# Tail of the head-group schedule: filler matmuls on TensorE and a different split of one group's weighted sum

A Trainium2 kernel in Tile, reviewed for correctness before it was run.

## The reference

~~~python
import numpy as np
import jax
import jax.numpy as jnp
def _softmax(x, axis=-1):
    return jax.nn.softmax(x, axis=axis)
def _gelu(x):
    return jax.nn.gelu(x, approximate=True)
def _silu(x):
    return jax.nn.silu(x)
def _sigmoid(x):
    return jax.nn.sigmoid(x)
def _layernorm(x, axis=-1, eps=1e-05):
    m = jnp.mean(x, axis=axis, keepdims=True)
    v = jnp.var(x, axis=axis, keepdims=True)
    return (x - m) / jnp.sqrt(v + eps)
def _scatter_add(tgt, idx, src, axis=0):
    return tgt.at[idx].add(src)
def _segment_sum(src, seg, n):
    return jax.ops.segment_sum(src, seg, n)
kernel_name = 'mk_cond_resid_d1_seqx_r2_6301cc'
def setup_inputs(seed: int=0):
    np.random.seed(seed)
    _w = jnp.asarray
    def _rec_inputs():
        import jax
        import jax.numpy as jnp
        _rk = jax.random.key(seed)
        x = -0.0002928 + 1 * jax.random.normal(jax.random.fold_in(_rk, 1), (8, 512, 512), jnp.float32)
        _lenS = 512 - jax.random.randint(jax.random.fold_in(_rk, 7), (8,), 0, max(1, 512 // 4) + 1, jnp.int32)
        _lenS2 = 512 - jax.random.randint(jax.random.fold_in(_rk, 8), (8,), 0, max(1, 512 // 4) + 1, jnp.int32)
        cond_1024 = 0.0061147 + 1.02565 * jax.random.normal(jax.random.fold_in(_rk, 11), (8, 512), jnp.float32)
        return (x, cond_1024)
    x, cond_1024 = _rec_inputs()
    def _L0_cond_setup():
        import jax, jax.numpy as jnp
        import numpy as np
        D_MODEL = 512
        NUM_HEADS = 16
        HEAD_DIM = D_MODEL // NUM_HEADS
        def _split_heads(t):
            B, S, _ = t.shape
            return t.reshape(B, S, NUM_HEADS, HEAD_DIM).transpose(0, 2, 1, 3)
        key = jax.random.key(seed)
        ks = jax.random.split(key, 8)
        B, S = (4, 512)
        scale = 1.0 / np.sqrt(D_MODEL)
        return {'x': jax.random.normal(ks[0], (B, S, D_MODEL), jnp.float32), 'tokens': jax.random.normal(ks[1], (B, 1, D_MODEL), jnp.float32), 'Wq': jax.random.normal(ks[2], (D_MODEL, D_MODEL), jnp.float32) * scale, 'bq': jnp.zeros((D_MODEL,), jnp.float32), 'Wk': jax.random.normal(ks[3], (D_MODEL, D_MODEL), jnp.float32) * scale, 'bk': jnp.zeros((D_MODEL,), jnp.float32), 'Wv': jax.random.normal(ks[4], (D_MODEL, D_MODEL), jnp.float32) * scale, 'bv': jnp.zeros((D_MODEL,), jnp.float32)}
    _L0_cond_all = _L0_cond_setup()
    _L0_cond_in = {k: v for k, v in _L0_cond_all.items() if k in ('Wq', 'bq', 'Wk', 'bk', 'Wv', 'bv')}
    del _L0_cond_all
    return {'x': x, 'cond_1024': cond_1024, 'L0_cond_Wq': _L0_cond_in['Wq'], 'L0_cond_bq': _L0_cond_in['bq'], 'L0_cond_Wk': _L0_cond_in['Wk'], 'L0_cond_bk': _L0_cond_in['bk'], 'L0_cond_Wv': _L0_cond_in['Wv'], 'L0_cond_bv': _L0_cond_in['bv']}
def reference(x, cond_1024, L0_cond_Wq, L0_cond_bq, L0_cond_Wk, L0_cond_bk, L0_cond_Wv, L0_cond_bv):
    import jax
    import jax.numpy as jnp
    def _L0_cond_ref(x, tokens, Wq, bq, Wk, bk, Wv, bv):
        import jax, jax.numpy as jnp
        import numpy as np
        D_MODEL = 512
        NUM_HEADS = 16
        HEAD_DIM = D_MODEL // NUM_HEADS
        def _split_heads(t):
            B, S, _ = t.shape
            return t.reshape(B, S, NUM_HEADS, HEAD_DIM).transpose(0, 2, 1, 3)
        Q = _split_heads(x @ Wq.T + bq)
        K = _split_heads(x @ Wk.T + bk)
        V = _split_heads(x @ Wv.T + bv)
        tQ = _split_heads(tokens @ Wq.T + bq)
        tK = _split_heads(tokens @ Wk.T + bk)
        cQ = Q + tQ
        cK = K + tK
        scores = jnp.einsum('bhqd,bhkd->bhqk', cQ, cK) / jnp.sqrt(jnp.float32(HEAD_DIM))
        attn = jax.nn.softmax(scores, axis=-1)
        out = jnp.einsum('bhqk,bhkd->bhqd', attn, V)
        B, H, S, hd = out.shape
        return out.transpose(0, 2, 1, 3).reshape(B, S, D_MODEL)
    x = x + _L0_cond_ref(x, cond_1024[:, None, :], L0_cond_Wq, L0_cond_bq, L0_cond_Wk, L0_cond_bk, L0_cond_Wv, L0_cond_bv)
    return x
_drawn_inputs = setup_inputs
def setup_inputs(seed=0):
    import zlib
    import numpy as np
    out = dict(_drawn_inputs(seed))
    spreads = {'L0_cond_bq': (0.0, 0.38), 'L0_cond_bk': (0.0, 0.8), 'L0_cond_bv': (0.0, 0.1)}
    factors = {}
    for name, (base, spread) in spreads.items():
        noise = np.random.default_rng([zlib.crc32(name.encode()), seed]).standard_normal(out[name].shape)
        drawn = base * np.exp(spread * noise) if base else spread * noise
        out[name] = jnp.asarray(drawn.astype(out[name].dtype))
    for name, factor in factors.items():
        out[name] = (out[name] * factor).astype(out[name].dtype)
    return out
~~~

## The kernel before

This version passed the check below.

~~~python
import math
from contextlib import ExitStack
import concourse.bass as bass
import concourse.tile as tile
from concourse import mybir
from concourse.masks import make_identity
from concourse._compat import with_exitstack
F32 = mybir.dt.float32
BF16 = mybir.dt.bfloat16
AF = mybir.ActivationFunctionType
ALU = mybir.AluOpType
AX = mybir.AxisListType
@with_exitstack
def kernel_body(
    ctx: ExitStack,
    tc: tile.TileContext,
    x: bass.AP,
    cond: bass.AP,
    Wq: bass.AP,
    bq: bass.AP,
    Wk: bass.AP,
    bk: bass.AP,
    Wv: bass.AP,
    bv: bass.AP,
    out: bass.AP,
):
    nc = tc.nc
    P = 128
    B, S, D = x.shape
    HD = 32
    H = D // HD
    G = D // P
    HG = P // HD
    NP = HG // 2
    NS = S // P
    NC = D // P
    SCALE = 1.0 / math.sqrt(HD)
    T = B * G
    HS = S // 2
    const = ctx.enter_context(tc.tile_pool(name="const", bufs=1))
    stage = ctx.enter_context(tc.tile_pool(name="stage", bufs=3))
    xp = ctx.enter_context(tc.tile_pool(name="xp", bufs=4))
    xtp = ctx.enter_context(tc.tile_pool(name="xtp", bufs=2))
    qkp = ctx.enter_context(tc.tile_pool(name="qkp", bufs=3))
    ep = ctx.enter_context(tc.tile_pool(name="ep", bufs=13))
    op = ctx.enter_context(tc.tile_pool(name="op", bufs=2))
    ring = ctx.enter_context(tc.tile_pool(name="ring", bufs=1, space=bass.MemoryType.PSUM))
    psum = ring.tile([P, 8, 512], F32, tag="psum", name="psum")
    TURNS = [
        (7, 2, 0, 1, 3, 4, 5, 6),
        (7, 0, 3, 4, 5, 6, 1, 2),
        (3, 0, 4, 5, 1, 2, 6, 7),
        (2, 5, 0, 1, 6, 7, 3, 4),
        (7, 0, 5, 6, 3, 4, 1, 2),
        (3, 0, 4, 5, 1, 2, 6, 7),
        (4, 5, 0, 1, 6, 7, 2, 3),
        (5, 0, 6, 7, 1, 2, 3, 4),
        (2, 5, 6, 7, 3, 4, 0, 1),
        (2, 5, 3, 4, 0, 1, 6, 7),
        (2, 5, 0, 1, 6, 7, 3, 4),
        (2, 5, 6, 7, 3, 4, 0, 1),
        (2, 5, 3, 4, 6, 7, 0, 1),
    ]
    turn = [0]
    def banks(i, n=1):
        j = TURNS[turn[0]][i]
        return psum[:, j, :] if n == 1 else psum[:, j : j + n, :]
    def advance():
        turn[0] = (turn[0] + 1) % 8 if turn[0] < 8 else turn[0] + 1
    count = [0]
    def one():
        count[0] += 1
        return psum[:, (count[0] - 1) % 8, :]
    xs = {}
    def load_x(n):
        if n < B * NS:
            xs[n] = xp.tile([P, D], F32, tag="x", name=f"x_{n}")
            nc.sync.dma_start(xs[n], x[n // NS, n % NS * P : (n % NS + 1) * P, :])
    xr = {}
    def load_residual(t):
        b, g = divmod(t, G)
        xr[t] = op.tile([P, NS, P], F32, tag="xr", name=f"xr_{t}", bufs=3)
        nc.sync.dma_start(
            xr[t], x[b].rearrange("(c p) d -> p c d", p=P)[:, :, g * P : (g + 1) * P]
        )
        bias = bvb[:, g * P : (g + 1) * P].unsqueeze(1).broadcast_to([P, NS, P])
        nc.gpsimd.tensor_tensor(xr[t], xr[t], bias, ALU.add)
    ws = {}
    for n in ("v", "q", "k"):
        ws[n] = stage.tile([P, NC, D], F32, tag="w", name=f"w_{n}")
    def load_w(n, w, queue):
        wv = w.rearrange("(c p) d -> p c d", p=P)
        for c in range(NC):
            queue.dma_start(ws[n][:, c, :], wv[:, c, :])
    cond_sb = const.tile([B, D], F32, tag="cond", name="cond_sb")
    nc.sync.dma_start(cond_sb, cond)
    for n in range(NS):
        load_x(n)
    load_w("q", Wq, nc.scalar)
    load_w("k", Wk, nc.sync)
    bqk = const.tile([P, 2, NC], F32, tag="bqk", name="bqk")
    nc.sync.dma_start(bqk[:, 0, :], bq.rearrange("(c p) -> p c", p=P))
    nc.sync.dma_start(bqk[:, 1, :], bk.rearrange("(c p) -> p c", p=P))
    bvb = const.tile([P, D], F32, tag="bvb", name="bvb")
    nc.sync.dma_start(bvb, bv.rearrange("(o d) -> o d", o=1).broadcast_to([P, D]))
    load_w("v", Wv, nc.sync)
    ident = const.tile([P, P], F32, tag="ident", name="ident")
    make_identity(nc, ident)
    identb = const.tile([P, P], BF16, tag="identb", name="identb")
    nc.vector.tensor_copy(identb, ident)
    ones = const.tile([P, P], F32, tag="ones", name="ones")
    nc.vector.memset(ones, 1.0)
    onesb = const.tile([P, P], BF16, tag="onesb", name="onesb")
    nc.vector.memset(onesb, 1.0)
    split = []
    for i in range(2):
        m = const.tile([P, NS, HG, HD], BF16, tag=f"split{i}", name=f"split{i}")
        nc.vector.memset(m, 0.0)
        split.append(m)
    condT = const.tile([P, NC, HD], F32, tag="condT", name="condT")
    nc.vector.memset(condT, 0.0)
    xc = const.tile([P, 4, 2, HS], F32, tag="xc", name="xc")
    vs = [const.tile([P, NS, D], F32, tag=f"v{i}", name=f"v{i}") for i in range(2)]
    wT = {
        n: const.tile([P, NC, D], F32, tag=f"wT{n}", name=f"wT_{n}") for n in ("q", "k", "v")
    }
    def transpose_w(n, dc, pt):
        for cc in range(NC):
            nc.tensor.transpose(
                pt[:, cc * P : (cc + 1) * P], ws[n][:, dc, cc * P : (cc + 1) * P], ident
            )
        o = wT[n][:, :, dc * P : (dc + 1) * P]
        pv = pt.rearrange("p (c s) -> p c s", c=NC)
        if n == "q":
            if dc % 2:
                nc.vector.tensor_scalar(o, pv, SCALE, None, ALU.mult)
            else:
                nc.scalar.activation(o, pv, AF.Copy, scale=SCALE)
        elif dc % 2:
            nc.vector.tensor_copy(o, pv)
        else:
            nc.scalar.copy(o, pv)
    wc = {}
    def combine_w(n):
        wc[n] = stage.tile([P, 4, 2, HS], F32, tag="w", name=f"wc_{n}")
        if n == "v":
            blk = wT[n].rearrange("p k (two f) -> p k two f", two=2)
            blk = [[blk[:, j * 2 : j * 2 + 2, i, :] for j in range(2)] for i in range(2)]
            to = [wc[n][:, i, :, :] for i in range(4)]
        else:
            blk = wT[n].rearrange("p k (u two f) -> p k u two f", u=2, two=2)
            blk = [[blk[:, j * 2 : j * 2 + 2, :, i, :] for j in range(2)] for i in range(2)]
            to = [wc[n][:, i, :, :].rearrange("p k (u f) -> p k u f", u=2) for i in range(4)]
        nc.gpsimd.tensor_tensor(to[0], blk[1][0], blk[1][1], ALU.add)
        nc.gpsimd.tensor_tensor(to[1], to[0], blk[0][0], ALU.subtract)
        nc.gpsimd.tensor_tensor(to[2], blk[0][0], blk[1][0], ALU.subtract)
        nc.gpsimd.tensor_tensor(to[3], blk[0][1], to[1], ALU.subtract)
    xT = {}
    def transpose_x(n, pt, leaves=nc.vector.tensor_copy):
        b, sc = divmod(n, NS)
        if b >= B:
            return
        if sc == 0:
            xT[b] = xtp.tile([P, NC, S], F32, tag="xT", name=f"xT_{b}")
        for cc in range(NC):
            nc.tensor.transpose(
                pt[:, cc * P : (cc + 1) * P], xs[n][:, cc * P : (cc + 1) * P], ident
            )
        leaves(xT[b][:, :, sc * P : (sc + 1) * P], pt.rearrange("p (c s) -> p c s", c=NC))
        load_x(n + NS)
    def combine_x(b, half):
        if b >= B:
            return
        blk = [[xT[b][:, i * 2 : i * 2 + 2, j * HS : (j + 1) * HS] for j in range(2)] for i in range(2)]
        to = [xc[:, i, :, :] for i in range(4)]
        if half == 0:
            nc.vector.tensor_tensor(to[2], blk[1][1], blk[0][1], ALU.subtract)
            nc.vector.tensor_tensor(to[1], to[2], blk[0][0], ALU.add)
        else:
            nc.vector.tensor_tensor(to[0], blk[0][1], blk[0][0], ALU.subtract)
            nc.vector.tensor_tensor(to[3], blk[1][0], to[1], ALU.subtract)
    qkT = {}
    pairs = {}
    def pair_of(t, n):
        if (n, t // 2) not in pairs:
            pairs[n, t // 2] = qkp.tile([P, 2, S], F32, tag=n, name=f"{n}T_{t // 2}")
        return pairs[n, t // 2]
    def project_qk_part(t, n, cc, pt):
        b, g = divmod(t, G)
        nc.tensor.matmul(
            pt,
            wT[n][:, cc, g * P : (g + 1) * P],
            xT[b][:, cc, :],
            start=(cc == 0),
            stop=(cc == NC - 1),
        )
    def project_qk_end(t, n, pt):
        b, g = divmod(t, G)
        o = pair_of(t, n)[:, t % 2, :]
        add = tok[:, "qk".index(n), g, b : b + 1]
        if n == "q":
            nc.vector.tensor_scalar(o, pt, add, None, ALU.add)
        else:
            nc.scalar.activation(o, pt, AF.Identity, bias=add)
        qkT[n, t] = o
    def project_qk(t, n, pt):
        for cc in range(NC):
            project_qk_part(t, n, cc, pt)
        project_qk_end(t, n, pt)
    def project_v(n, pt):
        b, sc = divmod(n, NS)
        for cc in range(NC):
            nc.tensor.matmul(
                pt,
                xT[b][:, cc, sc * P : (sc + 1) * P],
                wT["v"][:, cc, :],
                start=(cc == 0),
                stop=(cc == NC - 1),
            )
        nc.vector.tensor_copy(vs[b % 2][:, sc, :], pt)
    MADE_OF = [("11", "11"), ("12", "21"), (3, "22"), ("22", 3), (0, 0), (1, 1), (2, 2)]
    def block_of_w(n, i, u, kc):
        f = MADE_OF[i - 1][0]
        if n == "v":
            at = slice(0, HS) if f != "22" else slice(HS, D)
            if isinstance(f, int):
                return wc[n][:, f, kc, :]
        else:
            g = u * 2 + (f == "22")
            at = slice(g * P, (g + 1) * P)
            if isinstance(f, int):
                return wc[n][:, f, kc, u * P : (u + 1) * P]
        return wT[n][:, kc + 2 * (f != "11"), at]
    def block_of_x(b, i, kc, at):
        f = MADE_OF[i - 1][1]
        if isinstance(f, int):
            return xc[:, f, kc, at]
        off = HS * (f == "22")
        return xT[b][:, kc + 2 * (f != "11"), at.start + off : at.stop + off]
    def product(n, b, u, i, pt, kcs=(0, 1), cols=None):
        for kc in kcs:
            w = block_of_w(n, i, u, kc)
            if n == "v":
                xb = block_of_x(b, i, kc, slice(u * P, (u + 1) * P))
                nc.tensor.matmul(pt, xb, w, start=(kc == kcs[0]), stop=(kc == kcs[-1]))
            else:
                xb = block_of_x(b, i, kc, cols or slice(0, HS))
                nc.tensor.matmul(pt, w, xb, start=(kc == kcs[0]), stop=(kc == kcs[-1]))
    def twice(a):
        return a.unsqueeze(1).broadcast_to([P, 2, HS])
    def halves(a):
        return a.rearrange("p (h s) -> p h s", h=2)
    def parts_of(n, b, u):
        if n == "v":
            v = vs[b % 2]
            return v[:, u::2, :HS], v[:, u + 2, :HS], v[:, u::2, HS:], v[:, u + 2, HS:]
        o = pair_of(b * G + u * 2, n)
        return halves(o[:, 0, :]), o[:, 0, HS:], halves(o[:, 1, :]), o[:, 1, HS:]
    def plus(n, b, u, g, o, pt, rest):
        if n == "v":
            nc.vector.tensor_tensor(o, pt, rest, ALU.add)
        else:
            add = tok[:, "qk".index(n), u * 2 + g, b : b + 1]
            nc.vector.scalar_tensor_tensor(o, pt, add, rest, ALU.add, ALU.add)
    def first_products(n, b, u, dens, small, at):
        one_, two_ = banks(0), banks(at)
        c1, c12, c2, c22 = parts_of(n, b, u)
        m1 = c2[:, 0, :]
        product(n, b, u, 1, one_[:, :HS])
        nc.scalar.copy(m1, one_[:, :HS])
        dens()
        small()
        product(n, b, u, 6, two_[:, :HS])
        w = P if n == "k" else HS
        product(n, b, u, 2, two_[:, HS : HS + w], (0,), slice(0, w))
        product(n, b, u, 7, one_[:, HS:])
        nc.vector.tensor_tensor(c12, two_[:, :HS], m1, ALU.add)
        nc.vector.tensor_tensor(c1[:, 0, :w], two_[:, HS : HS + w], m1[:, :w], ALU.add)
        if w < HS:
            nc.gpsimd.tensor_copy(c1[:, 0, w:], m1[:, w:])
        plus(n, b, u, 1, c22, one_[:, HS:], c12)
    def other_products(n, b, u, dens, small, at):
        dens()
        one_, two_ = banks(at[0]), banks(at[1])
        product(n, b, u, 4, one_[:, :HS])
        product(n, b, u, 5, one_[:, HS:])
        small()
        if n == "k":
            product(n, b, u, 2, two_[:, :P], (1,), slice(0, P))
            product(n, b, u, 2, two_[:, P:HS], (1, 0), slice(P, HS))
        else:
            product(n, b, u, 2, two_[:, :HS], (1,))
        product(n, b, u, 3, two_[:, HS:])
        c1, c12, c2, c22 = parts_of(n, b, u)
        nc.vector.tensor_tensor(c12, one_[:, HS:], c12, ALU.add)
        nc.vector.tensor_tensor(c2, halves(one_), twice(c22), ALU.add)
        plus(n, b, u, 0, c1, halves(two_), c1)
        if n != "v":
            for g in range(2):
                qkT[n, b * G + u * 2 + g] = pair_of(b * G + u * 2, n)[:, g, :]
    def project_pair(n, b, r, dens, small, at):
        if b >= B:
            dens()
            small()
        else:
            (first_products, other_products)[r % 2](n, b, r // 2, dens, small, at)
    nmax = {}
    sums = {}
    def open_max(t):
        if t not in nmax:
            nmax[t] = op.tile([P, NS, HG, 1], F32, tag="nmax", name=f"nmax_{t}", bufs=3)
            sums[t] = op.tile([P, NS, HG, 1], F32, tag="sums", name=f"sums_{t}", bufs=3)
    def row_max(t, qc, prs=range(NP)):
        if t >= T:
            return
        open_max(t)
        for j in range(HG):
            row_scores(t, qc, j, banks(HG + j))
        for pr in prs:
            row_max_of(t, qc, pr, banks(HG + pr * 2, 2))
    def row_scores(t, qc, j, pt):
        r = slice(j * HD, (j + 1) * HD)
        nc.tensor.matmul(
            pt,
            qkT["q", t][r, qc * P : (qc + 1) * P],
            qkT["k", t][r, :],
            start=True,
            stop=True,
        )
    def row_max_of(t, qc, pr, pt):
        nc.vector.tensor_reduce(
            nmax[t][:, qc, pr * 2 : pr * 2 + 2, 0], pt, AX.X, ALU.max, negate=True
        )
    def row_max_pair(t, qc, pr, at=2):
        open_max(t)
        for i in range(2):
            row_scores(t, qc, pr * 2 + i, banks(at + i))
        row_max_of(t, qc, pr, banks(at, 2))
    def row_max_pairs(t, of, late=()):
        open_max(t)
        for k, (qc, pr) in enumerate(of):
            for i in range(2):
                row_scores(t, qc, pr * 2 + i, banks(HG + k * 2 + i))
        row_max_of(t, *of[0], banks(HG, 2))
        for f in late:
            f()
        row_max_of(t, *of[1], banks(HG + 2, 2))
    def denominators(t, qc, prs=range(NP)):
        if t >= T - 1:
            return
        for j in [pr * 2 + i for pr in prs for i in range(2)]:
            dead = op.tile([P, S], F32, tag="dead", name=f"dead_{t}_{qc}_{j}")
            nc.scalar.activation(
                dead,
                banks(HG + j),
                AF.Exp,
                bias=nmax[t][:, qc, j, :],
                accum_out=sums[t][:, qc, j, :],
            )
    def split_max(t):
        if t >= T:
            return
        m, sp = nmax[t], split[t % 2]
        rest = op.tile([P, NS, HG, 1], F32, tag="rest", name=f"rest_{t}")
        nc.gpsimd.tensor_copy(sp[:, :, :, 0:1], m)
        nc.gpsimd.tensor_tensor(rest, m, sp[:, :, :, 0:1], ALU.subtract)
        nc.gpsimd.tensor_copy(sp[:, :, :, 1:2], rest)
        nc.gpsimd.tensor_tensor(sp[:, :, :, 2:3], rest, sp[:, :, :, 1:2], ALU.subtract)
    maxT = {}
    def transpose_max(t, bank, copy=nc.vector.tensor_copy):
        if t >= T:
            return
        pt = bank.bitcast(BF16)
        for qc in range(NS):
            nc.tensor.transpose(
                pt[:, qc * P : (qc + 1) * P],
                split[t % 2][:, qc, :, :].rearrange("p h e -> p (h e)"),
                identb,
            )
        maxT[t] = op.tile([P, S], BF16, tag="maxT", name=f"maxT_{t}")
        copy(maxT[t], pt[:, :S])
    es = {}
    def exponentials(t, kc, at=None):
        bank = [psum[:, i, :] for i in at] if at else [banks(i) for i in range(HG)]
        for j in range(HG):
            r = slice(j * HD, j * HD + 3)
            nc.tensor.matmul(bank[j], onesb[r, :], maxT[t][r, :], start=True, stop=False)
        for j in range(HG):
            r = slice(j * HD, (j + 1) * HD)
            nc.tensor.matmul(
                bank[j],
                qkT["k", t][r, kc * P : (kc + 1) * P],
                qkT["q", t][r, :],
                start=False,
                stop=True,
            )
        for pr in range(NP):
            e = ep.tile([P, 2, S], F32, tag="e", name=f"e_{t}_{kc}_{pr}")
            es[t, kc, pr] = e
            if pr == 0 or at:
                for i in range(2):
                    nc.scalar.activation(e[:, i, :], bank[pr * 2 + i], AF.Exp)
            else:
                nc.scalar.activation(e, banks(2, 2), AF.Exp)
    def times_v(t, kc, pt, chunks=range(NS)):
        b, g = divmod(t, G)
        for j in range(HG):
            nc.tensor.matmul(
                pt[j * HD : (j + 1) * HD, :],
                vs[b % 2][:, kc, (g * HG + j) * HD : (g * HG + j + 1) * HD],
                es[t, kc, j // 2][:, j % 2, :],
                start=(kc == chunks[0]),
                stop=(kc == chunks[-1]),
            )
    def times_ones(of, pt, start):
        for j in range(HG):
            nc.tensor.matmul(
                pt[j * HD : (j + 1) * HD, :],
                ones[:, :HD],
                of[j // 2][:, j % 2, :],
                start=start,
                stop=not start,
            )
    oT = {}
    def leave(t, pt):
        oT[t] = op.tile([P, S], F32, tag="oT", name=f"oT_{t}")
        nc.vector.tensor_copy(oT[t], pt)
    def weighted(t, pt):
        for kc in range(NS):
            times_v(t, kc, pt)
        leave(t, pt)
    def untranspose(o, pt):
        for qc in range(NS):
            nc.tensor.transpose(
                pt[:, qc * P : (qc + 1) * P], o[:, qc * P : (qc + 1) * P], ident
            )
    res = {}
    recs = {}
    def invert(t, den):
        recs[t] = op.tile([P, NS, HG, 1], F32, tag="rec", name=f"rec_{t}")
        nc.vector.reciprocal(recs[t], den)
    def divide(t, pt):
        res[t] = op.tile([P, NS, P], F32, tag="res", name=f"res_{t}")
        nc.vector.tensor_tensor(
            res[t].rearrange("p c (h e) -> p c h e", h=HG),
            pt.rearrange("p (c h e) -> p c h e", c=NS, h=HG),
            recs[t].broadcast_to([P, NS, HG, HD]),
            ALU.mult,
        )
    def finish(t):
        b, g = divmod(t, G)
        y = res.pop(t)
        last = nc.vector if t == T - 2 else nc.gpsimd
        last.tensor_tensor(y, y, xr.pop(t), ALU.add)
        nc.sync.dma_start(
            out[b].rearrange("(c p) d -> p c d", p=P)[:, :, g * P : (g + 1) * P], y
        )
    tok = const.tile([P, 2, NC, B], F32, tag="tok", name="tok")
    part = {}
    def condition(n, pt):
        for cc in range(NC):
            nc.tensor.matmul(pt[cc * HD : (cc + 1) * HD, :], condT[:, cc, :], wT[n][:, cc, :])
        part[n] = const.tile([P, D], F32, tag=f"part{n}", name=f"part_{n}")
        nc.scalar.copy(part[n], pt)
    def condition_end(n, pt):
        i = "qk".index(n)
        untranspose(part[n], pt)
        sum4 = const.tile([P, NC, B], F32, tag=f"sum4{n}", name=f"sum4_{n}")
        nc.vector.tensor_reduce(
            sum4,
            pt.rearrange("p (d c e) -> p d e c", d=NC, c=NC)[:, :, 0:B, :],
            AX.X,
            ALU.add,
        )
        if n == "q":
            nc.vector.tensor_scalar(bqk[:, 0, :], bqk[:, 0, :], SCALE, None, ALU.mult)
        b1 = bqk[:, i, :].unsqueeze(2).broadcast_to([P, NC, B])
        nc.vector.tensor_tensor(sum4, sum4, b1, ALU.add)
        nc.vector.tensor_tensor(tok[:, i], sum4, b1, ALU.add)
    ctx.enter_context(
        tc.manual_schedule(
            engines={
                mybir.EngineType.PE,
                mybir.EngineType.Activation,
                mybir.EngineType.DVE,
                mybir.EngineType.Pool,
            }
        )
    )
    warm = one()
    for _ in range(28):
        nc.tensor.matmul(warm[:, :P], onesb, onesb, start=True, stop=True)
    for c in range(NS):
        transpose_x(c, one())
        transpose_w("q", c, one())
        if c == 1:
            pc = one()
            for cc in range(NC):
                nc.tensor.transpose(
                    pc[:, cc * B : (cc + 1) * B], cond_sb[:, cc * P : (cc + 1) * P], ident[:B, :B]
                )
            nc.vector.tensor_copy(
                condT[:, :, 0:B], pc[:, : NC * B].rearrange("p (c b) -> p c b", b=B)
            )
    pq = one()
    for cc in range(NC):
        project_qk_part(0, "q", cc, pq)
    condition("q", one())
    for c in range(NC):
        transpose_w("k", c, one())
    condition_end("q", one())
    project_qk_end(0, "q", pq)
    condition("k", one())
    pk = one()
    for cc in range(NC):
        project_qk_part(0, "k", cc, pk)
        if cc == 1:
            condition_end("k", one())
    project_qk_end(0, "k", pk)
    transpose_w("v", 0, one())
    transpose_w("v", 1, one())
    turn[0] = 3
    def nothing():
        pass
    def burst_of_maxima(t, qc):
        row_max(t, qc)
        if qc == NS - 1:
            split_max(t)
        denominators(t, qc)
    burst_of_maxima(0, 0)
    project_qk(1, "q", banks(1))
    advance()
    burst_of_maxima(0, 1)
    project_qk(1, "k", banks(1))
    advance()
    burst_of_maxima(0, 2)
    transpose_w("v", 2, banks(0))
    transpose_w("v", 3, banks(1))
    transpose_x(NS, banks(2))
    project_qk(2, "q", banks(3))
    advance()
    burst_of_maxima(0, 3)
    for n in ("v", "q", "k"):
        combine_w(n)
    transpose_x(NS + 1, banks(0))
    project_v(0, banks(3))
    transpose_x(NS + 2, banks(1))
    project_qk(2, "k", banks(2))
    advance()
    burst_of_maxima(1, 0)
    project_v(1, banks(3))
    transpose_max(0, banks(1))
    transpose_x(NS + 3, banks(2))
    project_qk(3, "q", banks(0))
    load_residual(0)
    advance()
    half1, half2 = range(NS // 2), range(NS // 2, NS)
    parts = {}
    def first_half(t, pt):
        for kc in half1:
            times_v(t, kc, pt, half1)
        if not parts:
            parts["all"] = stage.tile([P, NC, D], F32, tag="w", name="parts")
        parts[t] = parts["all"][:, t % NC, :]
        nc.vector.tensor_copy(parts[t], pt)
    def second_half(t, pt):
        for kc in half2:
            times_v(t, kc, pt, half2)
        oT[t] = op.tile([P, S], F32, tag="oT", name=f"oT_{t}")
        nc.vector.tensor_tensor(oT[t], pt, parts[t], ALU.add)
        invert(t, sums[t])
    def output(t, pt):
        untranspose(oT[t], pt)
        divide(t, pt)
        finish(t)
    for t in range(T - 3):
        b, r = divmod(t, G)
        exponentials(t, 0)
        row_max(t + 1, 1)
        qk_of = ((t - 1) // G + 1, (t - 1) % G)
        dens = lambda: denominators(t + 1, 1)
        if r % 2:
            turn_x = lambda: transpose_x(t + NS + 3, banks(1), nc.vector.tensor_copy)
            project_pair("q", *qk_of, dens, turn_x, 3)
        else:
            transpose_x(t + NS + 3, banks(0), nc.scalar.copy)
            if t:
                project_pair("q", *qk_of, dens, nothing, (1, 3))
            else:
                dens()
                project_qk(3, "k", banks(1))
        advance()
        exponentials(t, 1)
        row_max(t + 1, 2)
        denominators(t + 1, 2)
        if t:
            invert(t - 1, sums[t - 1])
            weighted(t - 1, banks(0))
        else:
            project_v(2, banks(0))
        if r < 2:
            combine_x(b + 1, r)
        advance()
        exponentials(t, 2)
        row_max(t + 1, 3)
        split_max(t + 1)
        dens = lambda: denominators(t + 1, 3)
        if r % 2:
            project_pair("k", *qk_of, dens, lambda: output(t - 1, banks(1)), 3)
        elif t:
            project_pair("k", *qk_of, dens, nothing, (0, 2))
        else:
            dens()
            project_v(3, banks(0))
        load_residual(t + 1)
        advance()
        exponentials(t, 3)
        row_max(t + 2, 0)
        if t == T - 4:
            transpose_max(t + 1, banks(0), nc.scalar.copy)
            denominators(t + 2, 0)
            output(t - 1, banks(1))
            first_half(t, banks(3))
            break
        dens = lambda: denominators(t + 2, 0)
        def small():
            transpose_max(t + 1, banks(1))
            if t and r % 2 == 0:
                output(t - 1, banks(2))
        project_pair("v", b + 1, r, dens, small, (0, 2) if r % 2 else 3)
        advance()
    t = T - 3
    turn[0] = 8
    exponentials(t, 0)
    row_max(t + 1, 1)
    denominators(t + 1, 1)
    second_half(t - 1, banks(0))
    row_max_pair(t + 2, 0, 0)
    advance()
    exponentials(t, 1)
    row_max(t + 1, 2)
    denominators(t + 1, 2)
    output(t - 1, banks(0))
    row_max_pair(t + 2, 0, 1)
    advance()
    exponentials(t, 2)
    row_max(t + 1, 3)
    split_max(t + 1)
    denominators(t + 1, 3)
    first_half(t, banks(0))
    row_max_pair(t + 2, 1, 0)
    load_residual(t + 1)
    advance()
    exponentials(t, 3)
    row_max_pairs(
        t + 2, [(1, 1), (2, 0)], [lambda: transpose_max(t + 1, banks(0))]
    )
    load_residual(t + 2)
    advance()
    t = T - 2
    pv, pd = banks(0), banks(1)
    exponentials(t, 0)
    row_max_pairs(t + 1, [(2, 1), (3, 0)])
    second_half(t - 1, pd)
    exponentials(t, 1, (3, 4, 6, 7))
    row_max_pair(t + 1, 3, 1, HG + 2)
    split_max(t + 1)
    times_v(t, 0, pv)
    output(t - 1, pd)
    exponentials(t, 2, (3, 4, 0, 1))
    times_v(t, 1, pv)
    transpose_max(t + 1, pd)
    exponentials(t, 3, (6, 7, 3, 4))
    times_v(t, 2, pv)
    exponentials(t + 1, 0, (0, 1, 6, 7))
    times_v(t, 3, pv)
    leave(t, pv)
    invert(t, sums[t])
    t += 1
    exponentials(t, 1, (3, 4, 0, 1))
    untranspose(oT[t - 1], pd)
    divide(t - 1, pd)
    times_v(t, 0, pv)
    acc2 = stage.tile([P, NC, D], F32, tag="w", name="acc")
    acc = [acc2[:, pr * 2 : pr * 2 + 2, :] for pr in range(NP)]
    for pr in range(NP):
        nc.vector.tensor_tensor(acc[pr], es[t, 0, pr], es[t, 1, pr], ALU.add)
    exponentials(t, 2, (6, 7, 3, 4))
    times_v(t, 1, pv)
    for pr in range(NP):
        nc.vector.tensor_tensor(acc[pr], acc[pr], es[t, 2, pr], ALU.add)
    finish(t - 1)
    exponentials(t, 3, (0, 1, 6, 7))
    times_v(t, 2, pv)
    times_ones(acc, pd, True)
    times_ones([es[t, 3, pr] for pr in range(NP)], pd, False)
    times_v(t, 3, pv)
    den = stage.tile([P, NC, D], F32, tag="w", name="den")[:, 0, :]
    nc.scalar.copy(den, pd)
    oT[t] = op.tile([P, S], F32, tag="oT", name=f"oT_{t}")
    two = [slice(0, HS), slice(HS, S)]
    nc.vector.tensor_copy(oT[t][:, two[0]], pv[:, two[0]])
    nc.scalar.copy(oT[t][:, two[1]], pv[:, two[1]])
    pi, po = psum[:, 3, :], [psum[:, 4, :], psum[:, 6, :]]
    untranspose(den, pi)
    recs[t] = op.tile([P, NS, HG, 1], F32, tag="rec", name=f"rec_{t}")
    nc.vector.reciprocal(
        recs[t], pi.rearrange("p (c h e) -> p c h e", c=NS, h=HG)[:, :, :, 0:1]
    )
    res[t] = op.tile([P, NS, P], F32, tag="res", name=f"res_{t}")
    b, g = divmod(t, G)
    for i in range(2):
        cs = slice(i * 2, i * 2 + 2)
        for qc in (i * 2, i * 2 + 1):
            nc.tensor.transpose(
                po[i][:, qc * P : (qc + 1) * P], oT[t][:, qc * P : (qc + 1) * P], ident
            )
        nc.vector.tensor_tensor(
            res[t][:, cs].rearrange("p c (h e) -> p c h e", h=HG),
            po[i][:, two[i]].rearrange("p (c h e) -> p c h e", c=2, h=HG),
            recs[t][:, cs].broadcast_to([P, 2, HG, HD]),
            ALU.mult,
        )
        last = (nc.gpsimd, nc.vector)[i]
        last.tensor_tensor(res[t][:, cs], res[t][:, cs], xr[t][:, cs], ALU.add)
        (nc.sync, nc.scalar)[i].dma_start(
            out[b].rearrange("(c p) d -> p c d", p=P)[:, cs, g * P : (g + 1) * P], res[t][:, cs]
        )
_INS = [
    "x", "cond_1024", "L0_cond_Wq", "L0_cond_bq", "L0_cond_Wk", "L0_cond_bk", "L0_cond_Wv",
    "L0_cond_bv",
]
_OUTS = [((8, 512, 512), "float32")]
def kernel(**inputs):
    import numpy as _np
    import concourse.bacc as _bacc
    import concourse.tile as _tile
    from concourse import mybir as _mybir
    from concourse.bass_utils import run_bass_kernel_spmd as _run
    nc = _bacc.Bacc("TRN2", target_bir_lowering=False, num_devices=1)
    arrays, args = {}, []
    for name in _INS:
        a = _np.ascontiguousarray(inputs[name])
        arrays[f"in_{name}_dram"] = a
        args.append(nc.dram_tensor(f"in_{name}_dram", a.shape, _mybir.dt.from_np(a.dtype), kind="ExternalInput").ap())
    for i, (shape, dtype) in enumerate(_OUTS):
        dt = _mybir.dt.from_np(_np.dtype(dtype))
        args.append(nc.dram_tensor(f"out_{i}_dram", shape, dt, kind="ExternalOutput").ap())
    with _tile.TileContext(nc) as tc:
        kernel_body(tc, *args)
    r = _run(nc, [arrays], core_ids=[0])
    got = tuple(r.results[0][f"out_{i}_dram"] for i in range(len(_OUTS)))
    return got[0]
~~~

## The change

In the last groups TensorE waits for exponentials and row maxima, and idle gaps let its clock gate fall back to half rate. The change issues small bf16 matmuls of ones into a bank that is free at that point, so the array stays busy through two of the gaps. It also moves one more key chunk of group T-3's weighted sum into the early part, so that three chunks are summed in `first_half` and only the last is left for `second_half`. Both helpers now take the list of chunks, with the old halves as defaults.

~~~diff
--- before.py
+++ after.py
@@ -555,18 +555,18 @@
     load_residual(0)
     advance()
     half1, half2 = range(NS // 2), range(NS // 2, NS)
     parts = {}
-    def first_half(t, pt):
-        for kc in half1:
-            times_v(t, kc, pt, half1)
+    def first_half(t, pt, of=half1):
+        for kc in of:
+            times_v(t, kc, pt, of)
         if not parts:
             parts["all"] = stage.tile([P, NC, D], F32, tag="w", name="parts")
         parts[t] = parts["all"][:, t % NC, :]
         nc.vector.tensor_copy(parts[t], pt)
-    def second_half(t, pt):
-        for kc in half2:
-            times_v(t, kc, pt, half2)
+    def second_half(t, pt, of=half2):
+        for kc in of:
+            times_v(t, kc, pt, of)
         oT[t] = op.tile([P, S], F32, tag="oT", name=f"oT_{t}")
         nc.vector.tensor_tensor(oT[t], pt, parts[t], ALU.add)
         invert(t, sums[t])
     def output(t, pt):
@@ -630,25 +630,30 @@
         project_pair("v", b + 1, r, dens, small, (0, 2) if r % 2 else 3)
         advance()
     t = T - 3
     turn[0] = 8
+    def keep_busy(n):
+        for _ in range(n):
+            nc.tensor.matmul(banks(1)[:, :P], onesb[HD : 2 * HD, :], onesb[HD : 2 * HD, :], start=True, stop=True)
     exponentials(t, 0)
     row_max(t + 1, 1)
     denominators(t + 1, 1)
     second_half(t - 1, banks(0))
     row_max_pair(t + 2, 0, 0)
+    keep_busy(6)
     advance()
     exponentials(t, 1)
     row_max(t + 1, 2)
     denominators(t + 1, 2)
     output(t - 1, banks(0))
     row_max_pair(t + 2, 0, 1)
+    keep_busy(16)
     advance()
     exponentials(t, 2)
     row_max(t + 1, 3)
     split_max(t + 1)
     denominators(t + 1, 3)
-    first_half(t, banks(0))
+    first_half(t, banks(0), range(NS - 1))
     row_max_pair(t + 2, 1, 0)
     load_residual(t + 1)
     advance()
     exponentials(t, 3)
@@ -660,9 +665,9 @@
     t = T - 2
     pv, pd = banks(0), banks(1)
     exponentials(t, 0)
     row_max_pairs(t + 1, [(2, 1), (3, 0)])
-    second_half(t - 1, pd)
+    second_half(t - 1, pd, [NS - 1])
     exponentials(t, 1, (3, 4, 6, 7))
     row_max_pair(t + 1, 3, 1, HG + 2)
     split_max(t + 1)
     times_v(t, 0, pv)
~~~

## The check

The check is the build for the chip, then a run in the instruction-level simulator with its race detector on. The run must end, and the outputs must be finite and agree with the reference within bounds. The ways it can end:

A. it passes
B. a data race: two accesses to the same memory (SBUF, PSUM or DRAM) that nothing orders, a PSUM bank conflict among them
C. a semaphore race: a wait that different increments can meet, or an increment or clear that is not ordered with a wait and can change what the wait sees
D. deadlock or hang: instructions wait on each other for ever, whether the build finds the cycle, the simulator stops, or the run times out
E. NaN or inf turns up in an output or on the way
F. wrong values: finite, but they differ from the reference by more than the check allows
G. a read of memory that was never written or still holds another tile's data, or an access out of bounds
H. the build refuses the kernel: no space, an operand or instruction that the hardware rules do not allow, or a check of the builder such as low-precision accumulation
I. the chip stops the program with an error

## The review, before the run

The sizes are T = 32 and NS = HG = NC = 4, so the edited section starts at t = 29, with TURNS rows 8 to 12.

**1. The bank under `keep_busy`.** This is the riskiest place.
- Row 8 is (2, 5, 6, 7, 3, 4, 0, 1), so `banks(1)` is bank 5. In that turn only `exponentials(29, 0)` uses bank 5, for j = 1.
- The other users of row 8 are `row_max` and `denominators` on 3, 4, 0, 1, `second_half(28)` on 2, and `row_max_pair` on 6, 7.
- Row 9 is (2, 5, 3, 4, 0, 1, 6, 7), and bank 5 again belongs to j = 1 alone. `output` has 2, `row_max_pair` has 3, 4, and the maxima have 0, 1, 6, 7.
- ScalarE reads bank 5 in `nc.scalar.activation(e[:, i, :], bank[pr * 2 + i], AF.Exp)`, traced before the fillers. Tile sees the overlap on `psum` and makes the first filler wait for that read.
- `banks` reads `turn[0]` at the call, and both calls stand before `advance()`.

**2. Two TensorE writers of one bank.** The Trainium skill's PSUM page says writes from different row tiles into one bank and quadrant collide.
- The fillers use `onesb[HD : 2 * HD, :]`, partitions 32 to 63, which is row tile 1.
- The next writer of bank 5 is j = 1 in `exponentials(29, 1)` and then in `exponentials(29, 2)`. Its rows are 32 to 34 and then 32 to 63, the same row tile, so the writes land in issue order.
- Rows 9 and 10 both keep bank 5 at index 1.
- Neighbouring `row_scores` in other row tiles write other banks.

**3. Filler results and written-bits.**
- Each filler has `start=True, stop=True` and writes a finite 32.0 that nothing reads.
- The following group opens with `start=True, stop=False` over all 512 columns, clearing the bits and overwriting. The earlier group was closed with `stop=True`, so no open sum is damaged.

**4. Filler operands.** lhsT and rhs are both [32, 128] bf16 from partition 32, and the output is [128, 128] fp32 within one bank. `exponentials` already uses `onesb` at this row position, and the warm-up uses bf16 ones. `onesb` is fully set by memset.

**5. Split of the weighted sum.**
- `first_half(t, banks(0), range(NS - 1))` sums chunks 0, 1, 2. `start` is at kc = 0 and `stop` at kc = 2.
- `second_half(t - 1, pd, [NS - 1])` runs once t is 30, so it is group 29, chunk 3, with start and stop both true. Each chunk counts once.
- Group 28 keeps the defaults {0, 1} and {2, 3}.
- `parts` uses rows 0 and 1 for groups 28 and 29, so there is no overwrite.

**6. Reads of `es[29, 2, *]`.** `exponentials(t, 2)` is traced before this `first_half`, so the tiles exist and PE waits on ScalarE. Bank 2 was the j = 0 score bank of that turn, and its ScalarE read comes first. The DVE copy to `parts[29]` then precedes reuse of bank 2 in `exponentials(29, 3)`.

**7. Slots of tag "e", 13 buffers.**
- The fullest point is unchanged: 8 tiles of group 27 plus 4 of group 28 make 12.
- Counting from e_28_0_0, the 14th allocation needs the first release. `exponentials(30, 2)` begins with the 21st and needs the 8th and 9th, the last tile of group 28 and the first of 29.
- The two tiles of (29, 2) are now released earlier, so no allocation waits longer.
- Tags "w", "nmax", "sums", "oT" and "rec" keep their order.

**8. Deadlock.** The compute engines keep program order. Every new wait points backward in the trace: a filler to an earlier ScalarE read, and chunk 2 to an earlier exponential. No cycle can form.

**9. Numerics.** Only the grouping of an fp32 sum changes. The denominators in `sums[29]` are untouched.

The place that deserves least trust is the row-tile match between the fillers and the next writer of bank 5. It holds in both turns.

A 95%, B 2%, C 0.3%, D 0.7%, E 0.3%, F 0.5%, G 0.4%, H 0.6%, I 0.2%

Forecast: A.

## The result

The version passed the check. It also gave the right result on a Trainium2 chip.

## An earlier try

An earlier version of this change failed with a data race:

~~~text
PsumBankConflict: PSUM bank conflict (core 0): PE WRITE(psum_79) and the earlier PE WRITE(psum_79) both use PSUM bank 5, partitions 0-31, and nothing orders them: the earlier instruction is PE instruction #3642 and engine PE is only synchronized with PE instructions through #3628. PSUM collision: two Tensor Engine matmuls from different row tiles (stationary operands at SBUF partitions 0 and 32, tiling mode 32x128) write the same PSUM bank quadrant (partitions 0-127 and 0-127) without ordering. The PE array runs different row tiles of one tiling mode concurrently; on trn2 this is NRT error 1004 (PSUM_COLLISION) at 4 or more fp32 columns per matmul and silently wrong sums at 1-2 columns. Order the two with a semaphore wait, or put them on different banks. (neuron-cc's scheduler fences such pairs, in a pass concourse does not run; Tile serializes the accesses to each PSUM bank.)
Prior Instruction I-6075 :  PE Matmult out=[dt.float32@psum_79_set+2560:[[4096, 128], [1, 128]]] in=[dt.bfloat16@onesb_119_set:[[128, 32], [1, 128]], dt.bfloat16@onesb_119_set:[[128, 32], [1, 128]]] start_tensor_calc=True stop_tensor_calc=True tile_size=(32, 128) tile_position=(0, 0) ldweights=False 
[cut]
~~~

From that version to this one:

~~~diff
--- before.py
+++ after.py
@@ -633,7 +633,7 @@
     turn[0] = 8
     def keep_busy(n):
         for _ in range(n):
-            nc.tensor.matmul(banks(1)[:, :P], onesb[:HD, :], onesb[:HD, :], start=True, stop=True)
+            nc.tensor.matmul(banks(1)[:, :P], onesb[HD : 2 * HD, :], onesb[HD : 2 * HD, :], start=True, stop=True)
     exponentials(t, 0)
     row_max(t + 1, 1)
     denominators(t + 1, 1)
~~~

## Why

**Bank 5, where the earlier try failed.** `keep_busy` writes `banks(1)`, which is bank 5 in rows 8 and 9 of `TURNS`. The tool message agrees: the prior instruction's output starts at `psum_79_set+2560`, and 2560 / 512 fp32 = bank 5.

Before the fillers, bank 5 held the j = 1 scores of `exponentials(t, 0)` or `exponentials(t, 1)`. ScalarE reads them in `nc.scalar.activation(e[:, i, :], bank[pr * 2 + i], AF.Exp)`, and a filler that overwrites the bank has to wait for that read.

After the fillers nothing reads the bank before it is written again. The next writer is again TensorE, the j = 1 matmuls of the following `exponentials`, so no other engine's read separates the two. The message says so: PE "is only synchronized with PE instructions through #3628", while the earlier write is #3642. Only the PE array's own order remains, and for the checker that does not hold between different row tiles of one tiling mode that write the same bank quadrant.

In the earlier try the fillers took `onesb[:HD, :]`, at `tile_position=(0, 0)`, and the message names stationary operands at partitions 0 and 32. The j = 1 writer starts at partition 32 in both of its matmuls: `slice(j * HD, j * HD + 3)` and `slice(j * HD, (j + 1) * HD)`. With `onesb[HD : 2 * HD, :]` the filler lies in that same row tile. The two versions differ only in this line; one fails and the other passes, so the row tile decides.

The match holds in both places because rows 9 and 10, whose `exponentials` follow the two filler groups, keep 5 at index 1. Moving the fillers to `banks(0)` without moving their rows to partition 0 would pair them with the j = 0 writer and bring the mismatch back (not run).

**Values in bank 5.** Fillers leave 32.0 in 128 columns. The next group opens with `start=True, stop=False` over all 512 columns, so nothing of them survives. If the ones matmul opened without `start`, on a chip the filler would be added to the scores in its 128 columns (not run).

**The split sum of group 29.** `first_half(t, banks(0), range(NS - 1))` takes chunks 0, 1, 2, and `second_half(t - 1, pd, [NS - 1])` takes chunk 3 when t is 30. The list also goes on to `times_v`, whose flags are `start=(kc == chunks[0])` and `stop=(kc == chunks[-1])`, so the single chunk opens and closes its own group.

Had the list not been handed on, chunk 3 would run with `start` false under the default `range(NS)`. `pd` is bank 5 in row 12, just filled by `exponentials(30, 0)`, so on a chip the product would be added to old scores (not run). Leaving `half2` in the second call would count chunk 2 twice while the denominator counts it once (not run).

**Readiness of chunk 2.** `exponentials(t, 2)` stands before this `first_half` in code order. Those ScalarE instructions do not wait for anything in `first_half`, so TensorE waits backward only. The copy to `parts[29]` uses row 1 of the shared tile, apart from row 0 of group 28.

**Not settled.** The message does not show the second instruction, so its identity as a j = 1 matmul comes from the code. It is also not shown which of the two filler groups was reported. No timing is printed, so whether the fillers keep the clock up or save time is open. No run of the chunk 2 move apart from the fillers is printed.

## On a chip

The version gave the right result on a Trainium2 chip, but a right result alone does not show whether two row tiles ever came close in bank 5; the ordering rests on the code and on the tool message of the earlier try. Whether the fillers keep TensorE at full clock is open, since no timing is shown.

## The review in hindsight

The forecast was right, and the deciding step was the second point of the review: "The fillers use `onesb[HD : 2 * HD, :]`, partitions 32 to 63, which is row tile 1", compared with the rows of the next writer of the same bank. The earlier try failed on exactly that pairing with the other row tile.

The review also checked that "Rows 9 and 10 both keep bank 5 at index 1", which extends the match to both filler groups, and it named this match as the place of least trust. The split sum was closed by counting chunks per call and reading the flags in `times_v`.

The review did not spell out that no reader stands between the fillers and the next writer, which is why the row tile has to carry the order. That follows from its remark that nothing reads the filler result. No real flaw shows.

## What to carry to other kernels

When a matmul whose result nobody reads is added to a PSUM bank, find the next TensorE writer of that bank and compare the row tiles of the stationary operands, by start partition and tiling mode: no reader of the filler stands between them, and different row tiles of one tiling mode may run at once. Choose the filler's rows from the bank's next user, and repeat the check at every place the filler is issued, because the bank table may change from turn to turn.
